# A change to a kernel

A Trainium2 kernel in Tile for eight cores. Each change is traced through the code before it is run; then its result is given, and at the end why.

## The inputs

From the reference program:

~~~python
kernel_name = 'mk_xattn_seq_d2_seqx_r4_e4fad8'
~~~

The reference program's inputs, by name, type and shape, before any split over the cores:

~~~text
x: bfloat16 [4, 512, 320]
ctx_2048: bfloat16 [4, 512, 512]
fside_S_0: bfloat16 [512]
L0_xattn_Wq: bfloat16 [320, 320]
L0_xattn_Wk: bfloat16 [320, 512]
L0_xattn_Wv: bfloat16 [320, 512]
L0_xattn_Wk_ip: bfloat16 [320, 512]
L0_xattn_Wv_ip: bfloat16 [320, 512]
L0_xattn_Wo: bfloat16 [320, 320]
L0_xattn_bo: bfloat16 [320]
L1_xattn_W_q: bfloat16 [320, 320]
L1_xattn_W_k: bfloat16 [512, 320]
L1_xattn_W_v: bfloat16 [512, 320]
L1_xattn_W_k_ip: bfloat16 [512, 320]
L1_xattn_W_v_ip: bfloat16 [512, 320]
L1_xattn_W_out: bfloat16 [320, 320]
L1_xattn_b_out: bfloat16 [320]
~~~

## The kernel

This version passes the check below.

~~~python
from concourse import mybir
import concourse.bass as bass
from concourse.libnrt import PhysicalAddress, logical_to_physical_core_id
from concourse.kernels.custom_comms.operand import get_peer_info
BF = mybir.dt.bfloat16
F32 = mybir.dt.float32
AF = mybir.ActivationFunctionType
ALU = mybir.AluOpType
AX = mybir.AxisListType
H, D, C, CC, S, L = 20, 16, 320, 512, 256, 512
TXT = 77
Z_LO, Z_HI = 1e-6, 1e14
G0 = (0, 128, 192)
def input_shard_spec():
    return {
        "x": (("core_a", "core_b"), "hbm", None),
        "ctx_2048": (("core_a", "core_b"), None, None),
        "fside_S_0": ("hbm",),
    }
class K:
    def __init__(self, tc, ins, outs):
        self.tc, self.nc, self.ins, self.outs = tc, tc.nc, ins, outs
        self._ev = 0
        self.fillers = []
    def ev(self, out, in_):
        self._ev += 1
        if self._ev % 2:
            self.nc.vector.tensor_copy(out, in_)
        else:
            self.nc.scalar.copy(out, in_)
    def rsqrt(self, a):
        self.nc.scalar.activation(a, a, AF.Ln)
        self.nc.scalar.activation(a, a, AF.Exp, scale=-0.5)
    def mmt(self, shape, dt=F32):
        return self.ps_mm.tile(shape, dt, name="mm", tag="mm")
    def t(self, shape, name, dt=BF):
        return self.cp.tile(shape, dt, name=name)
    def fill(self, n=1):
        for _ in range(n):
            if self.fillers:
                self.fillers.pop(0)()
    def load(self):
        nc, ins, t = self.nc, self.ins, self.t
        self.x = t([128, 2, 320], "x")
        self.ET = t([128, 4, 512], "ET")
        self.WkT, self.WkiT, self.WvT, self.WviT = (t([128, 4, 320], n) for n in ("WkT", "WkiT", "WvT", "WviT"))
        def rows(eng, name, w):
            a = t([64, 5, w], name)
            eng.dma_start(out=a[:], in_=ins[name].rearrange("(c p) e -> p c e", p=64))
            return a
        def crows(eng, name):
            a = t([128, 3, 320], name)
            src = ins[name]
            nc.gpsimd.memset(a[0:64, 2, :], 0.0)
            eng.dma_start(out=a[:, 0:2, :], in_=src[0:256, :].rearrange("(c p) e -> p c e", p=128))
            eng.dma_start(out=a[64:128, 2, :], in_=src[256:320, :])
            return a
        def erows(eng, name, w):
            a = t([128, 4, w], name)
            eng.dma_start(out=a[:, :, 0:320], in_=ins[name].rearrange("(c p) e -> p c e", p=128))
            return a
        sy, sc = nc.sync, nc.scalar
        sc.dma_start(out=self.x[:], in_=ins["x"][0].rearrange("(c p) e -> p c e", p=128))
        self.Wq = rows(sc, "L0_xattn_Wq", 320)
        sy.dma_start_transpose(out=self.ET[:], in_=ins["ctx_2048"][0])
        sy.dma_start_transpose(out=self.WkiT[:], in_=ins["L0_xattn_Wk_ip"][:, :])
        sy.dma_start_transpose(out=self.WkT[:], in_=ins["L0_xattn_Wk"][:, :])
        sy.dma_start_transpose(out=self.WviT[:], in_=ins["L0_xattn_Wv_ip"][:, :])
        sy.dma_start_transpose(out=self.WvT[:], in_=ins["L0_xattn_Wv"][:, :])
        self.WoT = t([128, 3, 320], "WoT")
        sy.dma_start_transpose(out=self.WoT[:, 0:2], in_=ins["L0_xattn_Wo"][:, 0:256])
        sy.dma_start_transpose(out=self.WoT[:, 2:3], in_=ins["L0_xattn_Wo"][:, 192:320])
        self.Wk1 = erows(sy, "L1_xattn_W_k", 320)
        self.Wq1 = crows(sy, "L1_xattn_W_q")
        self.Wv1 = erows(sy, "L1_xattn_W_v", 324)
        self.Wki1 = erows(sy, "L1_xattn_W_k_ip", 320)
        self.Wvi1 = erows(sy, "L1_xattn_W_v_ip", 320)
        self.Wo1 = crows(sy, "L1_xattn_W_out")
        self.bo = t([128, 3], "bo")
        self.brow = t([128, 320], "brow")
        nc.gpsimd.memset(self.brow[:], 0.0)
        self.fs = t([128, 2], "fs")
        sy.dma_start(out=self.bo[:, 0:2], in_=ins["L0_xattn_bo"][0:256].rearrange("(c p) -> p c", p=128))
        sy.dma_start(out=self.bo[:, 2:3], in_=ins["L0_xattn_bo"][192:320].rearrange("(c p) -> p c", p=128))
        sy.dma_start(out=self.brow[0:1, :], in_=ins["L0_xattn_bo"][:].unsqueeze(0))
        sy.dma_start(out=self.brow[1:2, :], in_=ins["L1_xattn_b_out"][:].unsqueeze(0))
        sy.dma_start(out=self.fs[:], in_=ins["fside_S_0"][:].rearrange("(c p) -> p c", p=128))
    def warm(self, n):
        junk = self.ps_pv.tile([128, 512], F32, name="pv", tag="pv")
        for _ in range(n):
            self.nc.tensor.matmul(junk[:], self.ones[:, 0:128], self.ones[:], start=True, stop=True)
    def consts(self):
        nc, cp = self.nc, self.cp
        g = nc.gpsimd
        self.id = cp.tile([128, 128], BF, name="ident")
        self.ones = ones = cp.tile([128, 512], BF, name="ones")
        nc.vector.memset(ones[:], 1.0)
        g.affine_select(out=self.id[:], in_=ones[:, 0:128], pattern=[[-1, 128]], compare_op=ALU.is_equal,
                        fill=0.0, base=0, channel_multiplier=1)
        self.warm(9)
        bd = cp.tile([128, 3, 20], BF, name="bd")
        bd0 = cp.tile([128, 3, 20], BF, name="bd0")
        for k in range(3):
            g.affine_select(out=bd0[:, k], in_=ones[:, 0:20], pattern=[[-16, 20]], compare_op=ALU.is_ge,
                            fill=0.0, base=G0[k], channel_multiplier=1)
            g.affine_select(out=bd[:, k], in_=bd0[:, k], pattern=[[16, 20]], compare_op=ALU.is_ge,
                            fill=0.0, base=15 - G0[k], channel_multiplier=-1)
        g.memset(bd[0:64, 2], 0.0)
        self.bd = bd
        self.par = cp.tile([128, 2], F32, name="par")
        bv = bd[:, 0, 0:8].rearrange("p (a b) -> p b a", b=2)
        nc.vector.reduce_sum(self.par[:], bv, axis=AX.X)
        self.mt = cp.tile([128, 2], F32, name="mt")
        onef = cp.tile([128, 1], F32, name="onef")
        nc.vector.memset(onef[:], 1.0)
        g.affine_select(out=self.mt[:, 0:1], in_=onef[:], pattern=[[0, 1]], compare_op=ALU.is_ge,
                        fill=0.0, base=TXT - 1, channel_multiplier=-1)
        g.affine_select(out=self.mt[:, 1:2], in_=onef[:], pattern=[[0, 1]], compare_op=ALU.is_ge,
                        fill=0.0, base=-TXT, channel_multiplier=1)
        self.m508 = cp.tile([128, 1], F32, name="m508")
        g.affine_select(out=self.m508[:], in_=onef[:], pattern=[[0, 1]], compare_op=ALU.is_ge,
                        fill=0.0, base=123, channel_multiplier=-1)
        t = self.t
        self.ETz = t([128, 4, 512], "ETz")
        self.ETi = t([128, 4, 4], "ETi")
        self.xT = t([128, 2, 3, 128], "xT")
        self.WqT = t([128, 3, 320], "WqT")
        self.kT0 = t([128, 2, 3, 256], "kT0")
        self.own = t([128, 2248], "own")
        self.full = t([128, 2, 2248], "full")
        self.kT1 = self.full[:, :, 0:768].rearrange("p h (g k) -> p h g k", g=3)
        self.kT1o = self.own[:, 0:768].rearrange("p (g k) -> p g k", g=3)
        self.U = self.full[:, :, 768:1408].rearrange("p h (b k) -> p h b k", b=5)
        self.Uo = self.own[:, 768:1408].rearrange("p (b k) -> p b k", b=5)
        self.V1 = self.full[:, :, 1408:2248].rearrange("p h (c a d) -> p h c a d", c=2, a=20)
        self.V1o = self.own[:, 1408:2248].rearrange("p (c a d) -> p c a d", c=2, a=20)
        self.ETzo = t([128, 4, 256], "ETzo")
        self.ETk = t([128, 4, 128], "ETk")
        self.m1 = t([128, 4], "m1", F32)
        self.kT0s = t([128, 2, 3, 256], "kT0s")
        self.kT1s = t([128, 2, 3, 256], "kT1s")
        self.qbd0 = t([128, 2, 2, 3, 128], "qbd0")
        self.qbd1 = t([128, 2, 2, 3, 128], "qbd1")
        self.qbd0s = t([128, 2, 2, 3, 128], "qbd0s")
        self.qbd1s = t([128, 2, 2, 3, 128], "qbd1s")
        self.qT1 = t([128, 2, 3, 128], "qT1")
        self.V00 = t([128, 20, 34], "V00")
        self.V0 = t([128, 3, 20, 17], "V0")
        self.attn0 = t([128, 2, 320], "attn0")
        self.attn1 = t([128, 2, 320], "attn1")
        self.aT0 = t([128, 2, 3, 128], "aT0")
        self.aT1 = t([128, 2, 3, 128], "aT1")
        self.x1T = t([128, 2, 3, 128], "x1T")
        self.prob = t([128, 2, 128], "prob")
        g.memset(self.prob[:], 0.0)
        self.pT = t([128, 2, 128], "pT")
        self.o = [t([128, 320], f"o{k}") for k in range(2)]
        self.every = [t([128, 8, 320], f"every{k}") for k in range(2)]
        self.counts = t([128, 8, 24], "counts")
        self.okb = t([128, 24], "okb")
        g.memset(self.okb[:], 0.0)
        self.okt = t([128, 100], "okt", F32)
        self.flag = t([1, 1], "flag", mybir.dt.int32)
        self.rz0 = t([128, 2, 20, 2], "rz0", F32)
        self.raw = t([128, 2, 20, 22], "raw", F32)
        self.ipS = t([128, 2, 80], "ipS", F32)
        self.ripn = t([128, 4], "ripn", F32)
        self.En = t([128, 4, 4], "En")
        self.kib = t([128, 3, 20, 4], "kib")
        self.vib = t([128, 3, 20, 4], "vib")
        self.VW = t([128, 320], "VW")
        g.memset(self.VW[:], 0.0)
        nc.vector.memset(self.WqT[0:64, 2], 0.0)
        g.memset(self.V0[:, :, :, 16], 1.0)
        for k in range(2):
            g.tensor_copy(self.V00[:, :, 17 * k + 16], self.mt[:, k:k + 1].to_broadcast([128, 20]))
        g.memset(self.m1[:, 0:3], 1.0)
        g.tensor_copy(self.m1[:, 3:4], self.m508[:])
    def wqT(self):
        nc = self.nc
        p = [self.mmt([128, 2, 320], BF), self.mmt([128, 320], BF)]
        for c in range(3):
            for r in range(5):
                o = (p[1] if c == 2 else p[0][:, c])[:, r * 64:(r + 1) * 64]
                nc.tensor.transpose(o, self.Wq[:, r, G0[c]:G0[c] + 128], self.id[0:64, 0:64])
        nc.vector.tensor_copy(self.WqT[:, 0:2], p[0][:])
        nc.scalar.copy(self.WqT[64:128, 2], p[1][64:128])
    def rowsT(self, src, o, eng):
        nc = self.nc
        p = self.mmt([128, 3, 128], BF)
        for g in range(3):
            nc.tensor.transpose(p[:, g, :], src[:, G0[g]:G0[g] + 128], self.id[:])
        eng(o, p[:])
    def q_proj(self, W, xT, qbd, qs, qT=None):
        nc = self.nc
        p = self.mmt([128, 3, 128])
        for g in range(3):
            for kc in range(3):
                nc.tensor.matmul(p[:, g], W[:, kc, G0[g]:G0[g] + 128], xT[:, kc], start=kc == 0, stop=kc == 2)
        pf = p[:].rearrange("p g s -> p (g s)")
        nc.vector.tensor_tensor(qbd.rearrange("p h g s -> p h (g s)"), pf.unsqueeze(1).to_broadcast([128, 2, 384]),
                                self.par[:].unsqueeze(2).to_broadcast([128, 2, 384]), op=ALU.mult)
        self.swap(qs, qbd)
        if qT is not None:
            nc.scalar.copy(qT, p[:])
    def k0(self, g):
        nc = self.nc
        p = self.mmt([128, 512])
        def part(W, lo, hi):
            for ec in range(4):
                nc.tensor.matmul(p[:, lo:hi], W[:, ec, G0[g]:G0[g] + 128], self.ET[:, ec, lo:hi], start=ec == 0, stop=ec == 3)
        part(self.WkiT, TXT, 512)
        def text():
            part(self.WkT, 0, TXT)
            nc.vector.tensor_copy(self.kT0[:, :, g], p[:].rearrange("p (h k) -> p h k", h=2))
            self.swap(self.kT0s[:, :, g], self.kT0[:, :, g])
        return text
    def k1(self):
        nc = self.nc
        for g in range(3):
            p = self.mmt([128, 256])
            for ec in range(4):
                nc.tensor.matmul(p[:], self.Wk1[:, ec, G0[g]:G0[g] + 128], self.ETzo[:, ec, :], start=ec == 0, stop=ec == 3)
            nc.vector.tensor_copy(self.kT1o[:, g], p[:])
    def v0(self, c, k):
        nc = self.nc
        p = self.mmt([128, 320])
        W = self.WviT if k else self.WvT
        for ec in range(4):
            nc.tensor.matmul(p[:], self.ET[:, ec, c * 128:(c + 1) * 128], W[:, ec, :], start=ec == 0, stop=ec == 3)
        pv = p[:].rearrange("p (h d) -> p h d", d=16)
        if c == 0:
            nc.vector.tensor_scalar(self.V00[:, :, 17 * k:17 * k + 16], pv, self.mt[:, k:k + 1], None, op0=ALU.mult)
        else:
            nc.vector.tensor_copy(self.V0[:, c - 1, :, 0:16], pv)
    def ip_tokens(self):
        nc, cp = self.nc, self.cp
        sq, sql, sqf = self.t([128, 4, 4], "sq"), self.t([128, 4, 4], "sql"), self.t([128, 4, 4], "sqf", F32)
        nc.vector.tensor_mul(sqf[:], self.ETi[:], self.ETi[:])
        nc.vector.tensor_copy(sq[:], sqf[:])
        nc.vector.tensor_sub(sql[:], sqf[:], sq[:])
        pn = self.mmt([128, 4])
        for k in range(8):
            nc.tensor.matmul(pn[:], self.ones[:, 0:128], (sq if k < 4 else sql)[:, k % 4, :], start=k == 0, stop=k == 7)
        nc.vector.tensor_scalar(self.ripn[:], pn[:], 1e-24, None, op0=ALU.max)
        self.rsqrt(self.ripn[:])
        nc.vector.tensor_scalar(self.ripn[:], self.ripn[:], 0.5, None, op0=ALU.mult)
    def gram(self):
        nc, o = self.nc, self.ETzo
        p = self.mmt([128, 4, 128])
        for ec in range(4):
            nc.tensor.matmul(p[:, 0:2].rearrange("p b k -> p (b k)"), o[:, ec, 0:128], o[:, ec, :], start=ec == 0, stop=ec == 3)
        for ec in range(4):
            nc.tensor.matmul(p[:, 2], o[:, ec, 128:256], o[:, ec, 128:256], start=ec == 0, stop=ec == 3)
        q = self.mmt([128, 2, 128])
        for ec in range(4):
            nc.tensor.matmul(q[:].rearrange("p b k -> p (b k)"), self.ETk[:, ec, :], self.ETz[:, ec, 256:512], start=ec == 0, stop=ec == 3)
        nc.vector.tensor_copy(self.Uo[:, 0:3:2], p[:, 0:3:2])
        nc.vector.tensor_scalar(self.Uo[:, 1], p[:, 1], 2.0, None, op0=ALU.mult)
        nc.vector.tensor_scalar(self.Uo[:, 3:5], q[:], 2.0, None, op0=ALU.mult)
    def ublk(self, k, m):
        if m < 2:
            return self.U[:, 0, k + m]
        if k >= 2:
            return self.U[:, 1, k + m - 4]
        return self.U[:, k, m + 1]
    def v1(self, c):
        nc = self.nc
        p = self.mmt([128, 324])
        for ec in range(4):
            nc.tensor.matmul(p[:], self.ETzo[:, ec, c * 128:(c + 1) * 128], self.Wv1[:, ec, :], start=ec == 0, stop=ec == 3)
        nc.vector.tensor_copy(self.V1o[:, c, :, 0:16], p[:, 0:320].rearrange("p (h d) -> p h d", d=16))
        nc.vector.tensor_tensor(self.En[:, c], p[:, 320:324], self.ripn[:], op=ALU.mult)
        nc.gpsimd.tensor_copy(self.V1o[:, c, :, 17:21], self.En[:, c].unsqueeze(1).to_broadcast([128, 20, 4]))
    def pair(self):
        tc = self.tc
        with tc.collective(replica_groups=[list(range(8))], shared_outs=[self.full[:]], sems=1, alternate_barrier_sems=True) as cc:
            recv = cc.sems[0]
            for arm in tc.SwitchCoreId([mybir.EngineType.Pool], n=128):
                r = arm.logical % 8
                core = lambda k: PhysicalAddress.from_phys(logical_to_physical_core_id(arm.logical - r + k))
                inc = 0
                for k in (r ^ 1, r):
                    to = get_peer_info(arm.pa, core(k))
                    cc.remote_dma(self.full[:, r % 2, :], self.own[:], remote_sem=recv, pid=to.peer_pid,
                                  routing_id=to.peer_routing_id, dma_engine_mask=to.peer_dma_mask)
                    inc += bin(get_peer_info(core(k), arm.pa).peer_dma_mask).count("1")
                cc.wait_inc(recv, inc, acquire=[self.full[:]])
        self.swap(self.kT1s[:], self.kT1)
    def ib(self, W, o):
        nc = self.nc
        p = self.mmt([128, 3, 4])
        for g in range(3):
            for ec in range(4):
                nc.tensor.matmul(p[:, g], W[:, ec, G0[g]:G0[g] + 128], self.ETi[:, ec, :], start=ec == 0, stop=ec == 3)
        nc.vector.tensor_tensor(o[:], p[:].unsqueeze(2).to_broadcast([128, 3, 20, 4]),
                                self.bd[:].unsqueeze(3).to_broadcast([128, 3, 20, 4]), op=ALU.mult)
    def vw(self):
        nc = self.nc
        p = self.mmt([128, 320])
        for g in range(3):
            nc.tensor.matmul(p[0:80], self.vib[:, g].rearrange("p h n -> p (h n)"), self.Wo1[:, g, :], start=g == 0, stop=g == 2)
        nc.vector.tensor_copy(self.VW[0:80], p[0:80])
    def swap(self, o, a):
        self.nc.sync.dma_start(out=o[0:64], in_=a[64:128])
        self.nc.sync.dma_start(out=o[64:128], in_=a[0:64])
    def scores(self, st, n, kT, qbd, sw=None, guard=None):
        nc = self.nc
        P = self.wp.tile([128, 2, 2, 2, 256], BF, name="P", tag="P", bufs=9)
        mk = lambda: self.ps_sc.tile([128, 2, 2, 256], F32, name="sc", tag="sc")
        def mm(sc, c2, c, i):
            pr = 2 * n + i
            g, j = (pr // 4, pr % 4) if pr < 8 else (2, pr - 6)
            k, q = kT, qbd
            if sw is not None and c2:
                (k, q), j = sw, (j + 2) % 4
            k0 = (c2 * 2 + c) * 128
            nc.tensor.matmul(sc[:, i, c], k[32 * j:32 * j + 32, c2, g, c * 128:c * 128 + 128],
                             q[32 * j:32 * j + 32, st, :, g, :], start=True, stop=guard is None, tile_position=(32 * j, 0))
            if guard is not None:
                nc.tensor.matmul(sc[:, i, c], guard[0][:, k0:k0 + 128], guard[1][:, 2 * pr:2 * pr + 2, :], start=False, stop=True)
        if sw is None:
            for c2 in range(2):
                sc = mk()
                for c in range(2):
                    for i in range(2):
                        mm(sc, c2, c, i)
                nc.scalar.activation(P[:, c2], sc[:], AF.Exp, scale=0.25)
        else:
            sc = [mk(), mk()]
            for c in range(2):
                for c2 in range(2):
                    for i in range(2):
                        mm(sc[c2], c2, c, i)
            for c2 in range(2):
                nc.scalar.activation(P[:, c2], sc[c2][:], AF.Exp, scale=0.25)
        return P
    def pv0(self, st, n, P):
        nc = self.nc
        pv = self.ps_pv.tile([128, 4, 34], F32, name="pv", tag="pv")
        first = True
        for i in range(4):
            h = 4 * n + i
            for c in range(4):
                rhs = self.V00[:, h, :] if c == 0 else self.V0[:, c - 1, h, :]
                o = pv[:, i, :] if c == 0 else pv[:, i, 17:34]
                nc.tensor.matmul(o, P[:, c // 2, i // 2, c % 2, (i % 2) * 128:(i % 2) * 128 + 128], rhs, start=first, stop=(c == 3), skip_group_check=True)
                first = False
        r0 = self.wp.tile([128, 4, 34], F32, name="r0", tag="r0")
        nc.vector.tensor_copy(r0[:], pv[:])
        pvv = r0[:].rearrange("p i (t d) -> p i t d", t=2)
        rz = self.rz0[:, st, 4 * n:4 * n + 4, :]
        nc.vector.reciprocal(rz, pvv[:, :, :, 16])
        tm = self.wp.tile([128, 4, 2, 16], F32, name="tm", tag="tm")
        nc.gpsimd.tensor_tensor(tm[:], pvv[:, :, :, 0:16], rz.unsqueeze(3).to_broadcast([128, 4, 2, 16]), op=ALU.mult)
        av = self.attn0[:, st].rearrange("p (h d) -> p h d", d=16)[:, 4 * n:4 * n + 4, :]
        nc.gpsimd.tensor_add(av, tm[:, :, 0, :], tm[:, :, 1, :])
    def mid_t(self, st):
        self.rowsT(self.attn0[:, st], self.aT0[:, st], self.nc.scalar.copy)
    def mid_a(self, st):
        nc = self.nc
        p = self.mmt([128, 3, 128])
        for g in range(3):
            for kc in range(3):
                nc.tensor.matmul(p[:, g], self.WoT[:, kc, G0[g]:G0[g] + 128], self.aT0[:, st, kc, :], start=kc == 0, stop=kc == 2)
        for g in range(3):
            nc.vector.scalar_tensor_tensor(self.x1T[:, st, g], p[:, g], self.bo[:, g:g + 1], self.xT[:, st, g], op0=ALU.add, op1=ALU.add)
    def mid_b(self, st):
        self.q_proj(self.Wq1, self.x1T[:, st], self.qbd1[:, st], self.qbd1s[:, st], self.qT1[:, st])
    def mid_c(self, st):
        nc = self.nc
        p = self.mmt([128, 3, 32])
        for g in range(3):
            nh = (8, 8, 4)[g]
            nc.tensor.matmul(p[:, g, 0:nh * 4], self.qT1[:, st, g, :],
                             self.kib[:, g, 8 * g:8 * g + nh, :].rearrange("p h n -> p (h n)"), start=True, stop=True)
        nc.vector.tensor_scalar(self.ipS[:, st], p[:].rearrange("p g n -> p (g n)")[:, 0:80], 0.25, None, op0=ALU.mult)
    def ym(self, m, P, z):
        nc = self.nc
        y = self.mmt([128, 512])
        for k in range(m + 1):
            nc.tensor.matmul(y[:], self.ublk(k, m), P[:, k // 2, :, k % 2, :], start=k == 0, stop=k == m)
        nc.vector.tensor_tensor(z[:, m].rearrange("p (i s) -> p i s", i=2), y[:].rearrange("p (i s) -> p i s", i=2), P[:, m // 2, :, m % 2, :], op=ALU.mult)
    def pv1(self, n, P):
        nc = self.nc
        pv = self.ps_pv.tile([128, 4, 22], F32, name="pv", tag="pv")
        first = True
        for i in range(4):
            for c in range(4):
                nc.tensor.matmul(pv[:, i, 0:21], P[:, c // 2, i // 2, c % 2, (i % 2) * 128:(i % 2) * 128 + 128], self.V1[:, c // 2, c % 2, 4 * n + i, :],
                                 start=first, stop=(c == 3), skip_group_check=True)
                first = False
        return pv
    def zadd(self, z, zp, a, b, k):
        self.nc.gpsimd.tensor_add(zp[:, k], z[:, a], z[:, b])
    def zsum(self, st, n, z, pv):
        nc = self.nc
        nz = z.shape[1]
        for i in range(4):
            for c in range(nz):
                nc.tensor.matmul(pv[:, i, 21:22], z[:, c, i * 128:(i + 1) * 128], self.ones[:, 0:1],
                                 start=False, stop=(c == nz - 1), skip_group_check=True)
        if nz < 4:
            nc.vector.tensor_copy(self.raw[:, st, 4 * n:4 * n + 4, :], pv[:])
    def chain(self, st, h0, h1, last=None):
        nc, wp = self.nc, self.wp
        nh = h1 - h0
        r = self.raw[:, st, h0:h1, :]
        t = lambda shape, name: wp.tile(shape, F32, name=name, tag=name + str(nh))
        rz, zf, n2, f = t([128, nh], "rz1"), t([128, nh], "zf"), t([128, nh], "n2"), t([128, nh, 4], "f")
        mx, sm = t([128, nh], "mx"), t([128, nh], "sm")
        bc = lambda a, n: a.unsqueeze(2).to_broadcast([128, nh, n])
        def s0():
            nc.vector.reciprocal(rz[:], r[:, :, 16])
            nc.vector.scalar_tensor_tensor(zf[:], r[:, :, 16], 1e-24, r[:, :, 16], op0=ALU.mult, op1=ALU.mult)
            at = self.attn1[:, st].rearrange("p (h d) -> p h d", d=16)[:, h0:h1, :]
            nc.vector.tensor_tensor(at, r[:, :, 0:16], bc(rz[:], 16), op=ALU.mult)
        def s1():
            nr = nh if last is None else nh - 4
            nc.vector.tensor_tensor(n2[:, 0:nr], r[:, 0:nr, 21], zf[:, 0:nr], op=ALU.max)
            if last is None:
                self.rsqrt(n2[:])
        def s1b():
            nc.vector.tensor_tensor(n2[:, nh - 4:nh], last, zf[:, nh - 4:nh], op=ALU.max)
            self.rsqrt(n2[:])
        def s2():
            nc.vector.tensor_tensor(f[:], r[:, :, 17:21], bc(n2[:], 4), op=ALU.mult)
            ips = self.ipS[:, st].rearrange("p (h n) -> p h n", n=4)[:, h0:h1, :]
            nc.vector.tensor_tensor(f[:], f[:], ips, op=ALU.add)
            nc.vector.reduce_max(mx[:], f[:], axis=AX.X)
            nc.vector.tensor_tensor(f[:], f[:], bc(mx[:], 4), op=ALU.subtract)
            nc.scalar.activation(f[:], f[:], AF.Exp)
        def s3():
            nc.vector.reduce_sum(sm[:], f[:], axis=AX.X)
            nc.vector.reciprocal(sm[:], sm[:])
            pr = self.prob[:, st, 0:80].rearrange("p (h n) -> p h n", n=4)[:, h0:h1, :]
            nc.vector.scalar_tensor_tensor(pr, f[:], self.fs[:, st:st + 1], bc(sm[:], 4), op0=ALU.mult, op1=ALU.mult)
        return [s0, s1, s2, s3] if last is None else [s0, s1, s1b, s2, s3]
    def final_t(self, st):
        nc = self.nc
        self.rowsT(self.attn1[:, st], self.aT1[:, st], nc.scalar.copy)
    def final_p(self, st):
        nc = self.nc
        p = self.mmt([128, 128], BF)
        nc.tensor.transpose(p[:], self.prob[:, st, :], self.id[:])
        nc.scalar.copy(self.pT[:, st], p[:])
    def final_o(self, st):
        nc = self.nc
        self.po = [self.mmt([128, 160]) for _ in range(2)]
        for k, p in enumerate(self.po):
            cs = slice(160 * k, 160 * k + 160)
            nc.tensor.matmul(p[:], self.id[:], self.x[:, st, cs], start=True, stop=False)
            nc.tensor.matmul(p[:], self.ones[:, 0:128], self.brow[:, cs], start=False, stop=False)
            for aT, W in ((self.aT0, self.WoT), (self.aT1, self.Wo1)):
                for kc in range(3):
                    nc.tensor.matmul(p[:], aT[:, st, kc, :], W[:, kc, cs], start=False, stop=False)
    def final(self, st):
        nc = self.nc
        for k, p in enumerate(self.po):
            cs = slice(160 * k, 160 * k + 160)
            nc.tensor.matmul(p[:], self.pT[:, st], self.VW[:, cs], start=False, stop=True)
            (nc.scalar.copy if k else nc.vector.tensor_copy)(self.o[st][:, cs], p[:])
    def store(self, st, every):
        nc = self.nc
        ov = self.outs[0].rearrange("b (h s p) c -> p (b h) s c", h=2, s=2)
        for k in range(4):
            eng = (nc.sync, nc.scalar)[k % 2] if st else nc.sync
            eng.dma_start(out=ov[:, 2 * k:2 * k + 2, st], in_=every[:, 2 * k:2 * k + 2, 0:320])
    def gather(self, st):
        tc = self.tc
        every = self.every[st]
        outs = [every[:]] + ([self.counts[:]] if st else [])
        with tc.collective(replica_groups=[list(range(8))], shared_outs=outs, sems=1 + st, alternate_barrier_sems=True) as cc:
            recv = cc.sems[0]
            if st:
                inc = cc.remote_dma_broadcast_einops(self.counts[:], self.okb[:], remote_sem=cc.sems[1], repeat="R p f -> S p R f")
                cc.wait_inc(cc.sems[1], inc, acquire=[self.counts[:]])
            for arm in tc.SwitchCoreId([mybir.EngineType.Pool], n=128):
                r = arm.logical % 8
                core = lambda k: PhysicalAddress.from_phys(logical_to_physical_core_id(arm.logical - r + k))
                to = get_peer_info(arm.pa, core(0))
                cc.remote_dma(every[:, r, :], self.o[st][:], remote_sem=recv, pid=to.peer_pid, routing_id=to.peer_routing_id, dma_engine_mask=to.peer_dma_mask)
                if r == 0:
                    inc = sum(bin(get_peer_info(core(k), core(0)).peer_dma_mask).count("1") for k in range(8))
                    cc.wait_inc(recv, inc, acquire=[every[:]])
        self.store(st, every)
    def exchange(self, st):
        tc = self.tc
        every = self.every[st]
        with tc.collective(replica_groups=[list(range(8))], shared_outs=[every[:]], sems=1) as cc:
            (recv,) = cc.sems
            inc = cc.remote_dma_broadcast_einops(every[:], self.o[st][:], remote_sem=recv, repeat="R p f -> S p R f")
            cc.wait_inc(recv, inc, acquire=[every[:]])
        self.store(st, every)
    def check(self, z, ok, n, a, b):
        g = self.nc.gpsimd
        lo = self.wp.tile([128, n], F32, name="lo", tag=f"lo{n}")
        hi = self.wp.tile([128, n], F32, name="hi", tag=f"hi{n}")
        g.tensor_scalar(lo[:], z, a, None, op0=ALU.is_ge)
        g.tensor_scalar(hi[:], z, b, None, op0=ALU.is_le)
        g.tensor_tensor(ok, lo[:], hi[:], op=ALU.mult)
    def check0(self, st):
        self.check(self.rz0[:, st].rearrange("p h t -> p (h t)"), self.okt[:, 40 * st:40 * st + 40], 40, 1.0 / Z_HI, 1.0 / Z_LO)
    def check1(self, st):
        self.check(self.raw[:, st, :, 16], self.okb[:, 4:24] if st else self.okt[:, 80:100], 20, Z_LO, Z_HI)
    def check_sum(self):
        s = self.t([128, 1], "oksum", F32)
        self.nc.vector.reduce_sum(s[:], self.okt[:], axis=AX.X)
        self.nc.vector.tensor_copy(self.okb[:, 0:1], s[:])
    def verdict(self):
        nc = self.nc
        s = self.t([128, 1], "okall", F32)
        sb = self.t([128, 2], "okallb")
        nc.vector.reduce_sum(s[:], self.counts[:].rearrange("p r k -> p (r k)"), axis=AX.X)
        nc.vector.tensor_scalar(s[:], s[:], 960.0, None, op0=ALU.is_equal)
        nc.vector.tensor_copy(sb[:], s[:].to_broadcast([128, 2]))
        p = self.mmt([1, 2])
        nc.tensor.matmul(p[:], self.ones[:, 0:1], sb[:], start=True, stop=True)
        nc.vector.tensor_scalar(self.flag[:], p[:, 0:1], 127.5, None, op0=ALU.is_lt)
    def guard_rows(self, st, kT, qbd, split, kill):
        nc, cp = self.nc, self.cp
        mx = self.wp.tile([128, 20, 2], F32, name="gmx", tag="gmx", bufs=1)
        for h in range(20):
            pr, hh = h // 2, h % 2
            g, j = (pr // 4, pr % 4) if pr < 8 else (2, pr - 6)
            p = self.mmt([128, 512])
            nc.tensor.matmul(p[:], qbd[32 * j:32 * j + 32, st, hh, g, :], kT[32 * j:32 * j + 32, :, g, :],
                             start=True, stop=True, tile_position=(32 * j, 0))
            nc.vector.reduce_max(mx[:, h, 0:1], p[:, 0:split], axis=AX.X)
            nc.vector.reduce_max(mx[:, h, 1:2], p[:, split:512], axis=AX.X)
        m4 = self.wp.tile([128, 20, 4], BF, name="gm4", tag="gm4", bufs=1)
        nc.vector.tensor_scalar(m4[:, :, 0:2], mx[:], -1.0, None, op0=ALU.mult)
        nc.vector.scalar_tensor_tensor(m4[:, :, 2:4], mx[:], -1.0, m4[:, :, 0:2], op0=ALU.mult, op1=ALU.subtract)
        if kill:
            nc.vector.memset(m4[:, :, 1], -1e30)
            nc.vector.memset(m4[:, :, 3], 0.0)
        rows = self.wp.tile([128, 20, 128], BF, name="grow", tag="grow", bufs=1)
        nc.vector.memset(rows[:], 0.0)
        for h0 in range(0, 20, 4):
            p = self.mmt([4, 4, 128], BF)
            for i in range(4):
                nc.tensor.transpose(p[:, i], m4[:, h0 + i, :], self.id[:])
            nc.vector.tensor_copy(rows[0:4, h0:h0 + 4], p[:])
        mk = self.wp.tile([128, 4, 4], BF, name="gmk", tag="gmk", bufs=1)
        nc.vector.memset(mk[:], 0.0)
        for k in (0, 2):
            if kill:
                nc.vector.memset(mk[:, 0:3, k], 1.0)
                nc.vector.tensor_copy(mk[:, 3, k:k + 1], self.m508[:])
                nc.vector.tensor_scalar(mk[:, 3, k + 1:k + 2], self.m508[:], -1.0, 1.0, op0=ALU.mult, op1=ALU.add)
            else:
                nc.vector.memset(mk[:, 1:4, k + 1], 1.0)
                nc.vector.tensor_copy(mk[:, 0, k:k + 2], self.mt[:])
        ind = self.wp.tile([128, 512], BF, name="gind", tag="gind", bufs=1)
        nc.vector.memset(ind[:], 0.0)
        p = self.mmt([4, 4, 128], BF)
        for c in range(4):
            nc.tensor.transpose(p[:, c], mk[:, c, :], self.id[:])
        nc.vector.tensor_copy(ind[0:4], p[:].rearrange("r c k -> r (c k)"))
        return ind, rows
    def guarded(self, st):
        gr = self.guard_rows(st, self.kT0, self.qbd0, TXT, False)
        for n in range(5):
            self.pv0(st, n, self.scores(st, n, self.kT0, self.qbd0, guard=gr))
        self.mid_t(st)
        self.mid_a(st)
        self.mid_b(st)
        self.mid_c(st)
        gr = self.guard_rows(st, self.kT1, self.qbd1, 508, True)
        for n in range(5):
            P = self.scores(st, n, self.kT1, self.qbd1, guard=gr)
            z = self.wp.tile([128, 4, 512], BF, name="z", tag="z")
            for m in range(4):
                self.ym(m, P, z)
            pv = self.pv1(n, P)
            self.zsum(st, n, z, pv)
            self.nc.scalar.copy(self.raw[:, st, 4 * n:4 * n + 4, :], pv[:])
        for f in self.chain(st, 0, 20):
            f()
        self.final_t(st)
        self.final_p(st)
        self.final_o(st)
        self.final(st)
        self.exchange(st)
    def fallback(self):
        tc, nc = self.tc, self.nc
        fl = nc.values_load(self.flag[0:1, 0:1], min_val=0, max_val=1)
        with tc.If(fl != 0, preferred_fallthrough_block=False):
            self.guarded(0)
            self.guarded(1)
    def startup(self):
        nc = self.nc
        V = nc.vector.tensor_copy
        self.rowsT(self.x[:, 0], self.xT[:, 0], V)
        self.rowsT(self.x[:, 1], self.xT[:, 1], nc.scalar.copy)
        self.warm(4)
        self.wqT()
        self.warm(4)
        self.q_proj(self.WqT, self.xT[:, 0], self.qbd0[:, 0], self.qbd0s[:, 0])
        self.warm(4)
        self.k0(0)()
        self.t1 = self.k0(1)
        g = nc.gpsimd
        g.tensor_copy(self.ETi[:], self.ET[:, :, 508:512])
        g.memset(self.ETz[:, :, 508:512], 0.0)
        g.tensor_copy(self.ETz[:, :, 0:508], self.ET[:, :, 0:508])
        half = nc.gpsimd.partition_id() % 2
        g.tensor_copy(self.ETzo[:], self.ETz[:, :, bass.ds(half * 256, 256)])
        g.tensor_copy(self.ETk[:], self.ETz[:, :, bass.ds(half * 128, 128)])
        m1o = self.t([128, 2], "m1o", F32)
        g.tensor_copy(m1o[:], self.m1[:, bass.ds(half * 2, 2)])
        g.tensor_copy(self.V1o[:, :, :, 16], m1o[:].unsqueeze(2).to_broadcast([128, 2, 20]))
        g.tensor_copy(self.Wv1[:, :, 320:324], self.ETi[:])
        g.memset(self.WoT[0:64, 2], 0.0)
        for e in self.every:
            g.memset(e[:], 0.0)
    def main(self):
        V = self.nc.vector.tensor_copy
        L0 = [(st, n) for st in range(2) for n in range(5)]
        P, R = {}, {}
        sw0, sw1 = (self.kT0s, self.qbd0s), (self.kT1s, self.qbd1s)
        sc0 = lambda u: P.__setitem__(u, self.scores(*L0[u], self.kT0, self.qbd0, sw0 if u > 4 else None))
        sc1 = lambda u: R.__setitem__(u, self.scores(*L0[u], self.kT1, self.qbd1, sw1 if u % 5 else None))
        pv0 = lambda u: self.pv0(*L0[u], P.pop(u))
        k0, v0 = self.k0, self.v0
        sc0(0)
        self.t1()
        self.q_proj(self.WqT, self.xT[:, 1], self.qbd0[:, 1], self.qbd0s[:, 1])
        sc0(1)
        v0(1, 1), v0(2, 1), k0(2)()
        sc0(2)
        v0(3, 1), v0(0, 1), v0(0, 0)
        sc0(3)
        pv0(0), self.k1(), pv0(1)
        sc0(4)
        self.ip_tokens(), self.gram(), pv0(2)
        sc0(5)
        pv0(3), self.v1(0), self.v1(1), pv0(4)
        self.pair()
        sc0(6)
        pv0(5), self.mid_t(0)
        sc0(7)
        self.mid_a(0), pv0(6)
        sc0(8)
        self.mid_b(0), pv0(7)
        sc0(9)
        pv0(8)
        sc1(0)
        sc1(1)
        ib = self.ib
        late = {
            0: [lambda: sc1(2), lambda: pv0(9), lambda: ib(self.Wki1, self.kib), None],
            1: [lambda: sc1(3), lambda: self.mid_t(1), lambda: ib(self.Wvi1, self.vib), lambda: self.mid_a(1)],
            2: [lambda: sc1(4), lambda: self.mid_b(1), self.vw, lambda: self.mid_c(0)],
            3: [lambda: sc1(5), None, None, None],
            4: [lambda: (sc1(6), self.check0(0), self.check0(1)), lambda: self.mid_c(1), None, None],
        }
        prev = None
        cs = {}
        def zs():
            v, z, pv = prev
            self.zsum(*L0[v], z, pv)
        def st(v, k):
            if v in cs and k < len(cs[v]):
                cs[v][k]()
        for v in range(10):
            Pv = R.pop(v)
            j = late.get(v, [(lambda: sc1(v + 2)) if v < 8 else None, None, None, None])
            j = [f or (lambda: None) for f in j]
            z = self.wp.tile([128, 4, 512], BF, name="z", tag="z")
            zp = self.wp.tile([128, 2, 512], BF, name="zp", tag="zp") if v < 9 else None
            if v == 5:
                cs[5] = self.chain(0, 0, 20)
            if v == 7:
                cs[7] = self.chain(1, 0, 8)
            self.ym(3, Pv, z)
            j[0]()
            self.ym(0, Pv, z)
            if zp is not None:
                self.zadd(z, zp, 3, 0, 0)
            if prev is not None:
                zs()
            if v == 9:
                pv = self.pv1(4, Pv)
                self.nc.scalar.copy(self.raw[:, 1, 16:20, 0:21], pv[:, :, 0:21])
                self.check1(1)
                c = self.chain(1, 8, 20, pv[:, :, 21])
                c[0]()
                c[1]()
            self.ym(2, Pv, z)
            j[1]()
            st(v, 0)
            st(v, 1)
            self.ym(1, Pv, z)
            if zp is not None:
                self.zadd(z, zp, 2, 1, 1)
                z = zp
            if v < 9:
                pv = self.pv1(L0[v][1], Pv)
            j[2]()
            j[3]()
            st(v, 2)
            st(v, 3)
            if v == 6:
                self.final_t(0)
                self.check1(0)
                self.check_sum()
            if v == 7:
                self.final_p(0)
                self.final_o(0)
                self.final(0)
                self.gather(0)
            prev = (v, z, pv)
        self.final_t(1)
        zs()
        c[2]()
        self.final_o(1)
        c[3]()
        c[4]()
        self.final_p(1)
        self.final(1)
        self.gather(1)
        self.verdict()
    def run(self):
        tc = self.tc
        with tc.tile_pool(name="cp", bufs=1) as self.cp, tc.tile_pool(name="wp", bufs=4) as self.wp, \
             tc.tile_pool(name="psc", bufs=2, space=bass.MemoryType.PSUM) as self.ps_sc, \
             tc.tile_pool(name="ppv", bufs=1, space=bass.MemoryType.PSUM) as self.ps_pv, \
             tc.tile_pool(name="pmm", bufs=3, space=bass.MemoryType.PSUM) as self.ps_mm:
            self.nc.scalar.preload_act_table_set("natural_log_exp_and_others")
            with tc.manual_schedule(engines={mybir.EngineType.Pool, mybir.EngineType.PE}):
                self.consts()
                self.load()
                self.startup()
                self.main()
            self.fallback()
def kernel(tc, ins, outs):
    K(tc, ins, outs).run()
~~~

## The check

Each version is built for the chip and then run in the instruction-level simulator with its race detector on. The run must end, and the outputs must be finite and agree with the reference within bounds. A version can fail by a data race, a semaphore race, a deadlock, NaN or inf, wrong values, a read of memory that it has not written, or a refusal by the build. The simulator fills memory that was never written with NaN and refuses most reads of bytes that still belong to an earlier tile. Tile gives a tile its slot at its first write; tiles of one tag take their slots in the order in which the code first writes them, while other ready work may be reordered; a deadlock over slots is found when the kernel is built. The race detector takes semaphore waits and drains, with what follows from them, as order. Queue order serves between TensorE's matmuls and transposes, except in the row-tile case below; on another engine it does not order a compute instruction's write after an earlier compute instruction's read, whatever the distance. It also counts as data races, when nothing orders them, two engines on one PSUM bank and 32-partition quadrant, reads included; two matmuls from different row tiles of one tiling mode into one bank and quadrant; and two Pool instructions in which different Q7 cores both read or both write the same 16 partitions, the cores being counted from each operand's start partition. A wait on an engine's compute instruction covers its earlier compute instructions. Most reads of SBUF or PSUM bytes last written under another tensor's name are refused, padding included.

## Change 1, to the kernel above

~~~diff
--- before.py
+++ after.py
@@ -137,11 +137,9 @@
         self.ETzo = t([128, 4, 256], "ETzo")
         self.ETk = t([128, 4, 128], "ETk")
         self.m1 = t([128, 4], "m1", F32)
-        self.kT0s = t([128, 2, 3, 256], "kT0s")
         self.kT1s = t([128, 2, 3, 256], "kT1s")
         self.qbd0 = t([128, 2, 2, 3, 128], "qbd0")
         self.qbd1 = t([128, 2, 2, 3, 128], "qbd1")
-        self.qbd0s = t([128, 2, 2, 3, 128], "qbd0s")
         self.qbd1s = t([128, 2, 2, 3, 128], "qbd1s")
         self.qT1 = t([128, 2, 3, 128], "qT1")
         self.V00 = t([128, 20, 34], "V00")
@@ -165,7 +163,6 @@
         self.raw = t([128, 2, 20, 22], "raw", F32)
         self.ipS = t([128, 2, 80], "ipS", F32)
         self.ripn = t([128, 4], "ripn", F32)
-        self.En = t([128, 4, 4], "En")
         self.kib = t([128, 3, 20, 4], "kib")
         self.vib = t([128, 3, 20, 4], "vib")
         self.VW = t([128, 320], "VW")
@@ -191,7 +188,7 @@
         for g in range(3):
             nc.tensor.transpose(p[:, g, :], src[:, G0[g]:G0[g] + 128], self.id[:])
         eng(o, p[:])
-    def q_proj(self, W, xT, qbd, qs, qT=None):
+    def q_proj(self, W, xT, qbd, qs=None, qT=None):
         nc = self.nc
         p = self.mmt([128, 3, 128])
         for g in range(3):
@@ -200,8 +197,8 @@
         pf = p[:].rearrange("p g s -> p (g s)")
         nc.vector.tensor_tensor(qbd.rearrange("p h g s -> p h (g s)"), pf.unsqueeze(1).to_broadcast([128, 2, 384]),
                                 self.par[:].unsqueeze(2).to_broadcast([128, 2, 384]), op=ALU.mult)
-        self.swap(qs, qbd)
         if qT is not None:
+            self.swap(qs, qbd)
             nc.scalar.copy(qT, p[:])
     def k0(self, g):
         nc = self.nc
@@ -213,15 +210,13 @@
         def text():
             part(self.WkT, 0, TXT)
             nc.vector.tensor_copy(self.kT0[:, :, g], p[:].rearrange("p (h k) -> p h k", h=2))
-            self.swap(self.kT0s[:, :, g], self.kT0[:, :, g])
         return text
-    def k1(self):
-        nc = self.nc
-        for g in range(3):
-            p = self.mmt([128, 256])
-            for ec in range(4):
-                nc.tensor.matmul(p[:], self.Wk1[:, ec, G0[g]:G0[g] + 128], self.ETzo[:, ec, :], start=ec == 0, stop=ec == 3)
-            nc.vector.tensor_copy(self.kT1o[:, g], p[:])
+    def k1(self, g):
+        nc = self.nc
+        p = self.mmt([128, 256])
+        for ec in range(4):
+            nc.tensor.matmul(p[:], self.Wk1[:, ec, G0[g]:G0[g] + 128], self.ETzo[:, ec, :], start=ec == 0, stop=ec == 3)
+        nc.vector.tensor_copy(self.kT1o[:, g], p[:])
     def v0(self, c, k):
         nc = self.nc
         p = self.mmt([128, 320])
@@ -247,16 +242,18 @@
         nc.vector.tensor_scalar(self.ripn[:], self.ripn[:], 0.5, None, op0=ALU.mult)
     def gram(self):
         nc, o = self.nc, self.ETzo
-        p = self.mmt([128, 4, 128])
+        p = self.mmt([128, 3, 128])
         for ec in range(4):
             nc.tensor.matmul(p[:, 0:2].rearrange("p b k -> p (b k)"), o[:, ec, 0:128], o[:, ec, :], start=ec == 0, stop=ec == 3)
         for ec in range(4):
             nc.tensor.matmul(p[:, 2], o[:, ec, 128:256], o[:, ec, 128:256], start=ec == 0, stop=ec == 3)
+        nc.vector.tensor_copy(self.Uo[:, 0:3:2], p[:, 0:3:2])
+        nc.vector.tensor_scalar(self.Uo[:, 1], p[:, 1], 2.0, None, op0=ALU.mult)
+    def gram2(self):
+        nc = self.nc
         q = self.mmt([128, 2, 128])
         for ec in range(4):
             nc.tensor.matmul(q[:].rearrange("p b k -> p (b k)"), self.ETk[:, ec, :], self.ETz[:, ec, 256:512], start=ec == 0, stop=ec == 3)
-        nc.vector.tensor_copy(self.Uo[:, 0:3:2], p[:, 0:3:2])
-        nc.vector.tensor_scalar(self.Uo[:, 1], p[:, 1], 2.0, None, op0=ALU.mult)
         nc.vector.tensor_scalar(self.Uo[:, 3:5], q[:], 2.0, None, op0=ALU.mult)
     def ublk(self, k, m):
         if m < 2:
@@ -270,23 +267,19 @@
         for ec in range(4):
             nc.tensor.matmul(p[:], self.ETzo[:, ec, c * 128:(c + 1) * 128], self.Wv1[:, ec, :], start=ec == 0, stop=ec == 3)
         nc.vector.tensor_copy(self.V1o[:, c, :, 0:16], p[:, 0:320].rearrange("p (h d) -> p h d", d=16))
-        nc.vector.tensor_tensor(self.En[:, c], p[:, 320:324], self.ripn[:], op=ALU.mult)
-        nc.gpsimd.tensor_copy(self.V1o[:, c, :, 17:21], self.En[:, c].unsqueeze(1).to_broadcast([128, 20, 4]))
-    def pair(self):
-        tc = self.tc
-        with tc.collective(replica_groups=[list(range(8))], shared_outs=[self.full[:]], sems=1, alternate_barrier_sems=True) as cc:
-            recv = cc.sems[0]
-            for arm in tc.SwitchCoreId([mybir.EngineType.Pool], n=128):
-                r = arm.logical % 8
-                core = lambda k: PhysicalAddress.from_phys(logical_to_physical_core_id(arm.logical - r + k))
-                inc = 0
-                for k in (r ^ 1, r):
-                    to = get_peer_info(arm.pa, core(k))
-                    cc.remote_dma(self.full[:, r % 2, :], self.own[:], remote_sem=recv, pid=to.peer_pid,
-                                  routing_id=to.peer_routing_id, dma_engine_mask=to.peer_dma_mask)
-                    inc += bin(get_peer_info(core(k), arm.pa).peer_dma_mask).count("1")
-                cc.wait_inc(recv, inc, acquire=[self.full[:]])
-        self.swap(self.kT1s[:], self.kT1)
+        nc.vector.tensor_tensor(self.V1o[:, c, :, 17:21], p[:, 320:324].unsqueeze(1).to_broadcast([128, 20, 4]),
+                                self.ripn[:].unsqueeze(1).to_broadcast([128, 20, 4]), op=ALU.mult)
+    def pair(self, cc, k, a, b):
+        for arm in self.tc.SwitchCoreId([mybir.EngineType.Pool], n=128):
+            r = arm.logical % 8
+            core = lambda k: PhysicalAddress.from_phys(logical_to_physical_core_id(arm.logical - r + k))
+            inc = 0
+            for c in (r ^ 1, r):
+                to = get_peer_info(arm.pa, core(c))
+                cc.remote_dma(self.full[:, r % 2, a:b], self.own[:, a:b], remote_sem=cc.sems[k], pid=to.peer_pid,
+                              routing_id=to.peer_routing_id, dma_engine_mask=to.peer_dma_mask)
+                inc += bin(get_peer_info(core(c), arm.pa).peer_dma_mask).count("1")
+            cc.wait_inc(cc.sems[k], inc, acquire=[self.full[:, :, a:b]])
     def ib(self, W, o):
         nc = self.nc
         p = self.mmt([128, 3, 4])
@@ -304,36 +297,40 @@
     def swap(self, o, a):
         self.nc.sync.dma_start(out=o[0:64], in_=a[64:128])
         self.nc.sync.dma_start(out=o[64:128], in_=a[0:64])
-    def scores(self, st, n, kT, qbd, sw=None, guard=None):
-        nc = self.nc
-        P = self.wp.tile([128, 2, 2, 2, 256], BF, name="P", tag="P", bufs=9)
-        mk = lambda: self.ps_sc.tile([128, 2, 2, 256], F32, name="sc", tag="sc")
-        def mm(sc, c2, c, i):
-            pr = 2 * n + i
-            g, j = (pr // 4, pr % 4) if pr < 8 else (2, pr - 6)
-            k, q = kT, qbd
-            if sw is not None and c2:
-                (k, q), j = sw, (j + 2) % 4
-            k0 = (c2 * 2 + c) * 128
-            nc.tensor.matmul(sc[:, i, c], k[32 * j:32 * j + 32, c2, g, c * 128:c * 128 + 128],
-                             q[32 * j:32 * j + 32, st, :, g, :], start=True, stop=guard is None, tile_position=(32 * j, 0))
-            if guard is not None:
-                nc.tensor.matmul(sc[:, i, c], guard[0][:, k0:k0 + 128], guard[1][:, 2 * pr:2 * pr + 2, :], start=False, stop=True)
-        if sw is None:
-            for c2 in range(2):
-                sc = mk()
-                for c in range(2):
-                    for i in range(2):
-                        mm(sc, c2, c, i)
-                nc.scalar.activation(P[:, c2], sc[:], AF.Exp, scale=0.25)
-        else:
-            sc = [mk(), mk()]
-            for c in range(2):
-                for c2 in range(2):
-                    for i in range(2):
-                        mm(sc[c2], c2, c, i)
-            for c2 in range(2):
-                nc.scalar.activation(P[:, c2], sc[c2][:], AF.Exp, scale=0.25)
+    def sc_mm(self, sc, st, n, kT, qbd, c2, c, i, off=0, guard=None):
+        nc = self.nc
+        pr = 2 * n + i
+        g, j = (pr // 4, pr % 4) if pr < 8 else (2, pr - 6)
+        j = (j + off) % 4
+        k0 = (c2 * 2 + c) * 128
+        nc.tensor.matmul(sc[:, i, c], kT[32 * j:32 * j + 32, c2, g, c * 128:c * 128 + 128],
+                         qbd[32 * j:32 * j + 32, st, :, g, :], start=True, stop=guard is None, tile_position=(32 * j, 0))
+        if guard is not None:
+            nc.tensor.matmul(sc[:, i, c], guard[0][:, k0:k0 + 128], guard[1][:, 2 * pr:2 * pr + 2, :], start=False, stop=True)
+    def ptile(self):
+        return self.wp.tile([128, 2, 2, 2, 256], BF, name="P", tag="P", bufs=9)
+    def sct(self):
+        return self.ps_sc.tile([128, 2, 2, 256], F32, name="sc", tag="sc")
+    def half(self, P, c2, st, n, kT, qbd, guard=None):
+        sc = self.sct()
+        for c in range(2):
+            for i in range(2):
+                self.sc_mm(sc, st, n, kT, qbd, c2, c, i, 0, guard)
+        self.nc.scalar.activation(P[:, c2], sc[:], AF.Exp, scale=0.25)
+    def scores(self, st, n, kT, qbd, guard=None):
+        P = self.ptile()
+        for c2 in range(2):
+            self.half(P, c2, st, n, kT, qbd, guard)
+        return P
+    def scores4(self, st, n, kT, qbd, kTs, qbds):
+        P = self.ptile()
+        sc = [self.sct(), self.sct()]
+        for c in range(2):
+            for i in range(2):
+                self.sc_mm(sc[0], st, n, kT, qbd, 0, c, i)
+                self.sc_mm(sc[1], st, n, kTs, qbds, 1, c, i, 2)
+        for c2 in range(2):
+            self.nc.scalar.activation(P[:, c2], sc[c2][:], AF.Exp, scale=0.25)
         return P
     def pv0(self, st, n, P):
         nc = self.nc
@@ -591,17 +588,18 @@
     def startup(self):
         nc = self.nc
         V = nc.vector.tensor_copy
+        g = nc.gpsimd
+        g.tensor_copy(self.ETi[:], self.ET[:, :, 508:512])
         self.rowsT(self.x[:, 0], self.xT[:, 0], V)
         self.rowsT(self.x[:, 1], self.xT[:, 1], nc.scalar.copy)
         self.warm(4)
         self.wqT()
         self.warm(4)
-        self.q_proj(self.WqT, self.xT[:, 0], self.qbd0[:, 0], self.qbd0s[:, 0])
-        self.warm(4)
+        self.q_proj(self.WqT, self.xT[:, 0], self.qbd0[:, 0])
+        self.ip_tokens()
+        self.warm(3)
         self.k0(0)()
         self.t1 = self.k0(1)
-        g = nc.gpsimd
-        g.tensor_copy(self.ETi[:], self.ET[:, :, 508:512])
         g.memset(self.ETz[:, :, 508:512], 0.0)
         g.tensor_copy(self.ETz[:, :, 0:508], self.ET[:, :, 0:508])
         half = nc.gpsimd.partition_id() % 2
@@ -615,45 +613,55 @@
         for e in self.every:
             g.memset(e[:], 0.0)
     def main(self):
-        V = self.nc.vector.tensor_copy
         L0 = [(st, n) for st in range(2) for n in range(5)]
         P, R = {}, {}
-        sw0, sw1 = (self.kT0s, self.qbd0s), (self.kT1s, self.qbd1s)
-        sc0 = lambda u: P.__setitem__(u, self.scores(*L0[u], self.kT0, self.qbd0, sw0 if u > 4 else None))
-        sc1 = lambda u: R.__setitem__(u, self.scores(*L0[u], self.kT1, self.qbd1, sw1 if u % 5 else None))
+        def H(u, c2):
+            if not c2:
+                P[u] = self.ptile()
+            self.half(P[u], c2, *L0[u], self.kT0, self.qbd0)
+        def sc1(u):
+            if u in (0, 1, 5):
+                R[u] = self.scores(*L0[u], self.kT1, self.qbd1)
+            else:
+                R[u] = self.scores4(*L0[u], self.kT1, self.qbd1, self.kT1s, self.qbd1s)
         pv0 = lambda u: self.pv0(*L0[u], P.pop(u))
-        k0, v0 = self.k0, self.v0
-        sc0(0)
-        self.t1()
-        self.q_proj(self.WqT, self.xT[:, 1], self.qbd0[:, 1], self.qbd0s[:, 1])
-        sc0(1)
-        v0(1, 1), v0(2, 1), k0(2)()
-        sc0(2)
-        v0(3, 1), v0(0, 1), v0(0, 0)
-        sc0(3)
-        pv0(0), self.k1(), pv0(1)
-        sc0(4)
-        self.ip_tokens(), self.gram(), pv0(2)
-        sc0(5)
-        pv0(3), self.v1(0), self.v1(1), pv0(4)
-        self.pair()
-        sc0(6)
-        pv0(5), self.mid_t(0)
-        sc0(7)
-        self.mid_a(0), pv0(6)
-        sc0(8)
-        self.mid_b(0), pv0(7)
-        sc0(9)
-        pv0(8)
+        k0, v0, k1, v1 = self.k0, self.v0, self.k1, self.v1
+        H(0, 0), H(0, 1), self.t1(), self.gram()
+        H(1, 0), self.gram2()
+        H(1, 1), v0(1, 1)
+        H(2, 0), v0(2, 1)
+        H(2, 1)
+        t2 = k0(2)
+        H(3, 0), t2(), self.q_proj(self.WqT, self.xT[:, 1], self.qbd0[:, 1])
+        H(3, 1), v0(3, 1)
+        H(4, 0), v0(0, 1)
+        H(4, 1), v0(0, 0)
+        with self.tc.collective(replica_groups=[list(range(8))], shared_outs=[self.full[:]], sems=2, alternate_barrier_sems=True) as cc:
+            pv0(0)
+            H(5, 0), k1(0), pv0(1)
+            H(5, 1), k1(1), pv0(2)
+            H(6, 0), k1(2), pv0(3)
+            H(6, 1), pv0(4)
+            self.pair(cc, 0, 0, 768)
+            v1(0)
+            H(7, 0), self.mid_t(0)
+            v1(1)
+            H(7, 1)
+            self.pair(cc, 1, 768, 2248)
+        self.swap(self.kT1s[:], self.kT1)
+        self.mid_a(0)
+        pv0(5), H(8, 0), pv0(6)
+        self.mid_b(0)
+        H(8, 1), pv0(7)
         sc1(0)
-        sc1(1)
+        H(9, 0), pv0(8), H(9, 1)
         ib = self.ib
         late = {
-            0: [lambda: sc1(2), lambda: pv0(9), lambda: ib(self.Wki1, self.kib), None],
-            1: [lambda: sc1(3), lambda: self.mid_t(1), lambda: ib(self.Wvi1, self.vib), lambda: self.mid_a(1)],
-            2: [lambda: sc1(4), lambda: self.mid_b(1), self.vw, lambda: self.mid_c(0)],
-            3: [lambda: sc1(5), None, None, None],
-            4: [lambda: (sc1(6), self.check0(0), self.check0(1)), lambda: self.mid_c(1), None, None],
+            0: [lambda: sc1(1), None, lambda: ib(self.Wki1, self.kib), None],
+            1: [lambda: sc1(2), lambda: pv0(9), lambda: ib(self.Wvi1, self.vib), None],
+            2: [lambda: sc1(3), lambda: self.mid_t(1), self.vw, lambda: self.mid_a(1)],
+            3: [lambda: sc1(4), lambda: self.mid_b(1), lambda: self.mid_c(0), None],
+            4: [lambda: (sc1(5), self.check0(0), self.check0(1)), lambda: sc1(6), lambda: self.mid_c(1), None],
         }
         prev = None
         cs = {}
~~~

### Trace

1. Hunks in order.
 - `consts`: tiles `kT0s`, `qbd0s` and `En` go; SBUF use shrinks.
 - `q_proj`: `qs` becomes optional, and the swap runs only with `qT`.
 - `k0`: loses its swap.
 - `k1`: takes one `g`.
 - `gram`: splits into `gram` ([128,3,128] mm tile) and `gram2`.
 - `v1`: writes `V1o[..., 17:21]` from VectorE.
 - `pair`: takes `cc`, a semaphore index and a column range.
 - `scores`: becomes `sc_mm`, `ptile`, `sct`, `half`, `scores`, `scores4`.
 - `startup`: moves the `ETi` copy and `ip_tokens` forward.
 - `main`: reordered, with a two-semaphore collective wrapped round several steps.

2. Removed names. Does anything still read `kT0s`, `qbd0s` or `En`? The only readers were `sw0`, the swaps in `k0` and `q_proj`, and `v1`, and all of them are edited. `mid_b` still passes `qbd1s` and `qT1`, so `self.swap(qs, qbd)` still fills `qbd1s` for both `st`. `startup` and `main` call `q_proj` for `qbd0` with neither `qs` nor `qT`, so `None` is never swapped. The local `half` in `startup` does not touch the method `self.half`.

3. `startup`. `g.tensor_copy(self.ETi[:], self.ET[:, :, 508:512])` now heads this part of the Pool stream and waits for the ET transpose DMA. Could Pool's fixed order then block something PE needs first? `rowsT` needs `self.id`, made by Pool in `consts`; the `V00` and `prob` writes also come earlier. Nothing PE needs before `ip_tokens` follows it on Pool. `ip_tokens` reads `ETi` and `ones`, both written, and fills `ripn`, which `v1` reads much later.

4. PSUM room and mm slots. sc is 4096 B, two banks, times 2; pv is one bank; mm is three: 8 banks, as before. Held mm tiles: `self.t1` holds one over H(0,0) and H(0,1), which take only sc, and then `t1()` releases it. `t2 = k0(2)` holds one over H(3,0), again sc only. `gram` and `gram2` hold one each. No circular wait over three slots.

5. `k0` and `gram` flags. In `gram`, columns 0:256 accumulate to the end, then columns 256:384 start in the same bank. The second start clears bits, not data, and the first group is finished. The slice `p[:, 0:3:2]` picks blocks 0 and 2, and block 1 is doubled; `gram2` writes `Uo[:, 3:5]`. All five blocks are still written.

6. `v1`. Is the new operand set legal? `in0` is PSUM F32 broadcast to [128,20,4], `in1` is `ripn` in SBUF, and the output is bf16 in SBUF. The Trainium skill's PSUM page says a VectorE instruction may take at most one tensor input from PSUM; this has one. Column 16 comes from Pool in `startup`, 0:16 and 17:21 from VectorE, so no byte of `V1o` is left unwritten. The product is rounded to bf16 once, as `En` was.

7. Row tiles. In `sct`, `sc[:, i]` spans 512 F32, one whole bank per i. In `half` with n=0: i=0 uses row tile 0 in the first bank, i=1 row tile 1 in the second; c=1 repeats the same pairs. In `scores4` with n=4: pr=8 gives g=2, j=2, so sc[0] bank 0 uses row 2; the swapped operand uses (2+2)%4=0 in sc[1]'s first bank. pr=9 uses rows 3 and 1 in the remaining banks. One row tile per bank throughout, and a reused bank is released by the `activation` first. Rows 0:64 of `kT1s` hold `kT1` rows 64:128, so the values match, and `qbd1s` is swapped likewise.

8. Layer 0 order. H(0), H(1) use g=0, filled in `startup`. H(2), H(3) use g=1, and `t1()` runs before gram. H(4,0) uses g=2, and `t2()` comes after H(3,0), ahead of it. H(5,0) needs `qbd0[:, 1]`, projected right after `t2()`. pv0(0) needs V0 chunks 1,2,3 and both V00 halves: v0(1,1), v0(2,1), v0(3,1), v0(0,1), v0(0,0) all precede it. mid_t(0) follows pv0(0) to pv0(4).

9. P slots, nine. First writes: P0 to P8, R0, P9, R1, R2 and on. Before P5 is written pv0(0) has been issued; at P8, pv0(0) to pv0(5) have; at R0, up to pv0(7). Later, R2 finds only P9, R0 and R1 live. R5 and R6 at v=4 and R7 at v=5 also find free slots. Each release stands earlier in PE order than the write that could need it.

10. pv slot, one buffer. pv0(9) moved to `j[1]` of v=1, when the pv tile of v=0 may still be live. Does PE block there? In v=1 the order is ym(3), j[0], ym(0), `zs()`, ym(2), j[1]. `zs()` finishes the earlier pv and copies it to `raw` because nz is 2, so the slot is free before pv0(9). pv1 of v=1 comes after the `r0` copy. No cycle. pv0(9)'s Pool ops lie between the two `zadd` calls of v=1 and wait only on its own matmuls.

11. Second-layer order. R.pop(v) finds R1 from v=0, R2 from v=1, R3 from v=2, R4 from v=3, R5 and R6 from v=4, and R7 from v=5's default. mid_t(1) at v=2 follows pv0(9); mid_a(1) ends v=2; mid_b(1) is v=3 j[1], ahead of sc1(5). kib at v=0 precedes mid_c(0) at v=3; vib at v=1 precedes vw at v=2. mid_c(1) at v=4 precedes the chain of v=7. check0 at v=4 follows all of `rz0`.

12. `pair` indices. The lambda's own `k` hides the argument only inside itself; the loop variable is now `c`, so `cc.sems[k]` means 0 then 1. Columns 0:768 are kT1, 768:2248 U plus V1; together they cover 2248. k1(0), k1(1), k1(2) precede the first call; gram, gram2, v1(0), v1(1) precede the second. `inc` still counts the masks of r^1 and r, and each semaphore receives exactly one send from each. A fast peer's second send raises sems[1], so it cannot meet the wait on sems[0].

13. Pool blocking in the collective. The first `wait_inc` halts Pool until the partner's k1 data arrive. Pool's earlier work is pv0(0) to pv0(4), depending on nothing behind the wait. PE between the two waits runs v1, H(7) and mid_t(0), whose Pool inputs are all issued before. The second wait needs v1(1), which needs no later Pool work. No mutual wait appears. How the collective treats ordinary work placed inside its body is not printed.

14. Reads of `full`. No line inside the body reads it. The kT1s swap, sc1(0), ym and pv1 all come after both `acquire` ranges, which between them cover every column. The swap is a DMA on sync whose source carries the acquired range as its dependency.

15. Fallback. `guarded` calls `scores(..., guard=gr)`, `half` passes guard into `sc_mm` after offset 0, and `k0 = (c2 * 2 + c) * 128` is unchanged. Arguments line up.

16. Weighing. No fault was found. The riskiest new access is the two-part exchange into `full`, closed by `cc.wait_inc(cc.sems[k], inc, acquire=[self.full[:, :, a:b]])` with one semaphore per part. The remaining doubt is the unseen behaviour of the collective around interleaved work. The forecast is a pass.

Verdict before the run: it passes the check (chance of passing: 82 in 100).

### Result

The version passed the check.

## Why change 1 passed

A near version read memory that it had not written, or went out of bounds:

~~~text
concourse.bass_interp.WorkerFailure: Worker process crashed during simulation: 1 (exit code 1), 2 (exit code 1), 3 (exit code 1), 4 (exit code 1), 5 (exit code 1), 6 (exit code 1), 7 (exit code 1), 8 (exit code 1)
Worker 1 raised RuntimeError: Attempt to read data for sbuf tensor ETi_145 (id: 15) accessed memory that's uninitialized
(The other workers' errors are in this exception's `raised`, and on stderr.)
~~~

From that version to this one:

~~~diff
--- before.py
+++ after.py
@@ -589,4 +589,6 @@
         nc = self.nc
         V = nc.vector.tensor_copy
+        g = nc.gpsimd
+        g.tensor_copy(self.ETi[:], self.ET[:, :, 508:512])
         self.rowsT(self.x[:, 0], self.xT[:, 0], V)
         self.rowsT(self.x[:, 1], self.xT[:, 1], nc.scalar.copy)
@@ -599,6 +601,4 @@
         self.k0(0)()
         self.t1 = self.k0(1)
-        g = nc.gpsimd
-        g.tensor_copy(self.ETi[:], self.ET[:, :, 508:512])
         g.memset(self.ETz[:, :, 508:512], 0.0)
         g.tensor_copy(self.ETz[:, :, 0:508], self.ET[:, :, 0:508])
~~~

The change moves `self.ip_tokens()` from `main`, after `sc0(4)`, into `startup`, between `q_proj` and `self.k0(0)()`. That makes `ETi` an operand much earlier: `nc.vector.tensor_mul(sqf[:], self.ETi[:], self.ETi[:])`. Its only writer is `g.tensor_copy(self.ETi[:], self.ET[:, :, 508:512])`, so that copy must stand above the call in the code. Tile derives a dependency from accesses already traced; a read traced before its write gets no edge to it and meets raw memory.

This version puts the copy at the top of `startup`, ahead of both `rowsT` calls, so the VectorE read waits for Pool's write, and Pool's for the transposing DMA into `ET`.

The near version differs only there: `g = nc.gpsimd` and the copy stand after `self.t1 = self.k0(1)`, below `ip_tokens`. Its message, a read of `ETi_145` that "accessed memory that's uninitialized", names that tile; the `tensor_mul` in `ip_tokens` is the only read of `ETi` that stands above the copy there.

The exchange holds as well: each `pair` call announces its own `cc.sems[k]`, and `acquire=[self.full[:, :, a:b]]` makes later reads of those columns wait. By default `cc.wait_inc` itself only declares the count and stops no engine.

On a chip. No chip run of this version is shown, and a pass in the simulator leaves that open.

The trace in hindsight. The forecast was right. Step 3 decided it: it named the `ETi` copy as written before `ip_tokens` reads it, although step 16 ranked the exchange as the riskier access.

Step 13 is false: "The first `wait_inc` halts Pool until the partner's k1 data arrive." By default it executes nothing; later accesses of the acquired columns wait. Its conclusion of no mutual wait stands.

Step 9 counts one tile too many in "R2 finds only P9, R0 and R1 live": the last reads of R0, in `pv1` of v=0, stand before `sc1(2)`, so only P9, whose `pv0(9)` follows `sc1(2)`, and R1 still have reads to come. Its conclusion of free slots stands.

Step 13 also left open ordinary work inside the collective's body; the pass settles that for the simulator.

To carry over. When a change moves a consumer such as `ip_tokens` earlier in a Tile kernel, check that every operand's writer also stands above it in code order, since a read traced before its write gets no dependency on it.
